# A change to a kernel

A Trainium2 kernel in raw Bass. Each change is traced through the code before it is run; then its result is given, and at the end why.

## The inputs

From the reference program:

~~~python
kernel_name = 'mk_decoder_postln_d1_seqx_r8_18f8ac'
~~~

The reference program's inputs, by name, type and shape:

~~~text
x: float32 [4, 256, 256]
ctx_1024: float32 [4, 256, 128]
L0_attn_wq: float32 [256, 256]
L0_attn_wk: float32 [256, 256]
L0_attn_wv: float32 [256, 256]
L0_attn_wo: float32 [256, 256]
L0_attn_rel_pos: float32 [127, 8]
L0_xattn_in_proj_w: float32 [256, 128]
L0_xattn_conv_w: float32 [256, 1, 4]
L0_xattn_conv_b: float32 [256]
L0_xattn_x_proj_w: float32 [40, 256]
L0_xattn_dt_proj_w: float32 [256, 8]
L0_xattn_dt_proj_b: float32 [256]
L0_xattn_A_log: float32 [256, 16]
L0_xattn_D: float32 [256]
L0_ffn_Wr: float32 [256, 4]
L0_ffn_br: float32 [4]
L0_ffn_Wg: float32 [4, 256, 1024]
L0_ffn_Wu: float32 [4, 256, 1024]
L0_ffn_Wd: float32 [4, 1024, 256]
~~~

## The kernel

This version passes the check below. Parts that the changes do not touch are left out, as marked.

~~~python
from contextlib import ExitStack
import concourse.bass as bass
from concourse import mybir
F32 = mybir.dt.float32
BF16 = mybir.dt.bfloat16
F16 = mybir.dt.float16
I32 = mybir.dt.int32
U32 = mybir.dt.uint32
ALU = mybir.AluOpType
ACT = mybir.ActivationFunctionType
AX = mybir.AxisListType
P = 128
BATCH, SEQ, DM = 4, 256, 256
TOK = BATCH * SEQ
TT = TOK // P
KT = DM // P
HEADS, DH = 32, 8
HALF = 512
DC = 128
STATES, TAPS, RANK = 16, 4, 8
PAD = TAPS - 1
PB = PAD + SEQ
TABLE = 127
ROWS = 6 * DH
QUADS = HEADS // 4
VW = DH + 1
SPREAD = 2 * SEQ - 1
EXPERTS, DFF = 4, 1024
FT = DFF // P
SLOTS = TT + EXPERTS - 1
# ... lines 31 to 34 left out
XW = DM + 4
FAR = 2048
def decoder_layer(nc, x, ctx_in, wq, wk, wv, wo, rel_pos, in_proj_w, conv_w, conv_b, x_proj_w, dt_proj_w,
                  dt_proj_b, A_log, D, Wr, br, Wg, Wu, Wd, out):
    with ExitStack() as stack:
        def sb(name, shape, dt=F32):
            return stack.enter_context(nc.sbuf_tensor(name, shape, dt))
        def sem(name):
            return stack.enter_context(nc.semaphore(name))
# ... lines 44 to 50 left out
        identf = sb("identf", [P, P])
        flip = sb("flip", [P, P], F16)
        woT = sb("woT", [P, KT, DM])
        vaug = sb("vaug", [P, TT, HEADS, VW])
        hankel = sb("hankel", [P, KT, SEQ])
        hank_hi = sb("hank_hi", [P, KT, SEQ], F16)
        hank_lo = sb("hank_lo", [P, KT, SEQ], F16)
        yT = sb("yT", [P, KT, TOK])
# ... lines 59 to 62 left out
        rstd = sb("rstd", [P, TT])
# ... lines 64 to 67 left out
        top = [0]
        def carve(cols, *shape, dt=F32, rows=P):
            a = arena[0:rows, top[0]:top[0] + cols]
            top[0] += cols
            assert top[0] <= ARENA, top[0]
            if dt != F32:
                a = a.bitcast(dt)
            if len(shape) == 2:
                a = a.rearrange("p (a b) -> p a b", a=shape[0])
# ... lines 77 to 97 stand in the diff
        xpD = carve(KT * RANK, KT, RANK)
        dtw = carve(KT * RANK, KT, RANK)
        dtwT = carve(DM, rows=RANK)
        cw = carve(KT * TAPS, KT, TAPS)
# ... lines 102 to 146 stand in the diff
        x2T = carve(KT * TOK, KT, TOK)
        x2 = carve(TT * XW, TT, XW)
        lg = carve(TT * EXPERTS, TT, EXPERTS)
# ... lines 150 to 176 left out
        top[0] = 0
        onehot = [carve(SLOTS * P // 2, dt=F16) for _ in range(TT)]
        assert top[0] <= 3 * TT * DM
        rows_s = sb("rows_s", [P, SLOTS, XW])
        top[0] = 0
# ... lines 182 to 185 left out
        hT = carve(FT * P, FT, P)
        zrow = carve(DM)
        assert top[0] <= weights_at
        ps = stack.enter_context(nc.psum_tensor("ps", [P, 8, HALF], F32))
# ... lines 190 to 193 left out
        consts = sem("consts")
        pe_fill = sem("pe_fill")
        act_evac = sem("act_evac")
        dve_evac = sem("dve_evac")
        conv_done = sem("conv_done")
        u_ready = sem("u_ready")
        split_ready = sem("split_ready")
        dbu_ready = sem("dbu_ready")
# ... lines 202 to 204 left out
        scan_in = sem("scan_in")
        bc_ready = sem("bc_ready")
        da_ready = sem("da_ready")
        scanned = sem("scanned")
        prod_ready = sem("prod_ready")
        y_added = sem("y_added")
        pe_mark = sem("pe_mark")
        act_mark = sem("act_mark")
        dve_mark = sem("dve_mark")
        dve_order = sem("dve_order")
# ... lines 215 to 221 stand in the diff
        hank_in = sem("hank_in")
        hank_ready = sem("hank_ready")
        ones_rows = sem("ones_rows")
# ... lines 225 to 230 left out
        b_scores = sem("b_scores")
        p_ready = sem("p_ready")
        pv_done = sem("pv_done")
# ... lines 234 to 253 left out
        rows_in = [sem(f"rows_in{s}") for s in range(SLOTS)]
        xs_pe = sem("xs_pe")
        xs_out = sem("xs_out")
        w_in = sem("w_in")
# ... lines 258 to 262 left out
        ht_ready = sem("ht_ready")
        y_done = sem("y_done")
        z_ready = sem("z_ready")
# ... lines 266 to 286 stand in the diff
        def _(sp):
            sp.dma_start(ctx_tok, ctx_in.rearrange("b (t p) d -> p (b t) d", p=P)).then_inc(ld_ctx, 16)
            sp.dma_start(inw, in_proj_w.rearrange("(k p) d -> p k d", p=P)).then_inc(ld_ctx, 16)
            sp.dma_start(xpw, x_proj_w).then_inc(ld_ctx, 16)
            sp.dma_start(dtw, dt_proj_w.rearrange("(k p) r -> p k r", p=P)).then_inc(ld_ctx, 16)
            sp.dma_start(cw, conv_w.rearrange("(k p) o t -> p k (o t)", p=P)).then_inc(ld_ctx, 16)
            sp.dma_start(alog, A_log.rearrange("(k p) n -> p k n", p=P)).then_inc(ld_ctx, 16)
            with nc.allow_non_contiguous_dma(reason="three short vectors"):
                sp.dma_start(cb, conv_b.rearrange("(k p) -> p k", p=P)).then_inc(ld_ctx, 16)
                sp.dma_start(dtb, dt_proj_b.rearrange("(k p) -> p k", p=P)).then_inc(ld_ctx, 16)
                sp.dma_start(dcol, D.rearrange("(k p) -> p k", p=P)).then_inc(ld_ctx, 16)
            sp.dma_start(xres[:, :, :], x.rearrange("b (t p) d -> p (b t) d", p=P)).then_inc(ld_x, 16)
# ... lines 299 to 301 left out
            sp.dma_start(relrow, rel_pos.rearrange("(o t) d -> o t d", o=1)).then_inc(ld_misc, 16)
            sp.dma_start(wr_s[:, :, :], Wr.rearrange("(k p) e -> p k e", p=P)).then_inc(ld_misc, 16)
# ... lines 304 to 306 left out
            sp.wait_ge(diag_ready, 1)
            sp.dma_start(diag_d, diag[:, 0:SPREAD]).then_inc(diag_out, 16)
            sp.wait_ge(diag_out, 16)
            for qt in range(KT):
                sp.dma_start(hankel[:, qt, :],
                             bass.AP(tensor=diag_d.tensor, offset=P * (1 - qt),
# ... lines 313 to 323 stand in the diff
                    for st, src, i in ((qst, qp_d, qi), (kst, kp_d, ki)):
                        sp.dma_start(st[b % 2][lo:lo + DH, :, :],
                                     src[i][hh * P:(hh + 1) * P, b * SEQ:(b + 1) * SEQ]
                                     .rearrange("(h d) t -> d h t", d=DH)).then_inc(stack_in[b % 2][hh], 16)
            def send_max(b):
                sp.wait_ge(m_ready, b + 1)
                for hh in range(2):
# ... lines 331 to 360 stand in the diff
            g = nc.gpsimd
            order = [0]
            def link(ins):
                order[0] += 1
                ins.then_inc(pool_order, 1)
                pool.wait_ge(pool_order, order[0])
            link(g.memset(identf[:, :], 0.0))
            g.affine_select(out=identf[:, :], in_=identf[:, :], compare_op=ALU.not_equal, fill=1.0, base=0,
                            pattern=[[-1, P]], channel_multiplier=1).then_inc(consts, 1)
            g.memset(xpB, 0.0)
            g.memset(xpC, 0.0)
            g.memset(xin[:, :, :, 0:PAD], 0.0).then_inc(consts, 1)
            link(g.memset(flip[:, :], 0.0))
            g.affine_select(out=flip[:, :], in_=flip[:, :], compare_op=ALU.not_equal, fill=1.0, base=-(P - 1),
                            pattern=[[1, P]], channel_multiplier=1)
            link(g.memset(sel, 0.0))
            for k in range(3):
# ... lines 378 to 399 stand in the diff
                   allow_small_or_imprecise_dtypes=True)
            g.iota(iota16, pattern=[[1, SLOTS * P]], base=0, channel_multiplier=0,
                   allow_small_or_imprecise_dtypes=True)
# ... lines 403 to 407 left out
            g.affine_select(out=ltri, in_=ltri, compare_op=ALU.is_gt, fill=0.0, base=0,
                            pattern=[[1, P]], channel_multiplier=-1).then_inc(consts, 1)
# ... lines 410 to 422 left out
        def _(pe):
            mm = nc.tensor.matmul
            def begin(j):
                if j >= 8:
                    wait_evac(pe, j - 8)
                return j % 8
# ... lines 429 to 460 left out
            for w in range(4):
# ... lines 462 to 467 left out
                last.then_inc(pe_fill, 1)
            wait_evac(pe, F_WT + 3)
            for w, f in ((0, F_Q), (1, F_K)):
                for m in range(KT):
                    for hf in range(2):
                        bank = begin(f + 2 * m + hf)
                        for k in range(KT):
# ... lines 475 to 480 stand in the diff
                    for k in range(KT):
# ... lines 482 to 520 stand in the diff
                hh, h0 = pair // 8, 2 * pair % 16
                if n >= 2:
                    pe.wait_ge(a_max, n - 1)
                lo = 64 * hh
                for i in range(2):
                    mm(ps[:, bank, i * SEQ:(i + 1) * SEQ], qst[b % 2][lo:lo + ROWS, h0 + i, qt * P:(qt + 1) * P],
                       kst[b % 2][lo:lo + ROWS, h0 + i, :], start=(i == 0), stop=False, skip_group_check=True)
# ... lines 528 to 556 stand in the diff
                                  prob[2 * (n % 2) + kt][:, j * SEQ:(j + 1) * SEQ],
                                  start=(kt == 0), stop=(kt == KT - 1), skip_group_check=True)
                last.then_inc(pv_done, 1)
# ... lines 560 to 571 left out
            def tail(b, step):
                qt, k = step // 4, step % 4
# ... lines 574 to 588 left out
                last.then_inc(tail_pe, 1)
            for hh in range(2):
                pe.wait_ge(stack_in[0][hh], 16 * 12)
# ... lines 592 to 610 stand in the diff
            weigh(BATCH - 1, QUADS - 1)
            for step in range(8):
                tail(BATCH - 1, step)
# ... lines 614 to 638 left out
            mm(ps[:, 6, 0:EXPERTS * TT], ones_b, oh_cols, start=True, stop=True).then_inc(count_pe, 1)
# ... lines 640 to 645 left out
            for j in range(2 * ((SLOTS + 3) // 4)):
                k, s0 = j % 2, 4 * (j // 2)
                for i in range(min(4, SLOTS - s0)):
                    pe.wait_ge(rows_in[s0 + i], 16)
                    last = nc.tensor.transpose(ps[:, j, i * P:(i + 1) * P],
# ... lines 651 to 664 stand in the diff
                for f in range(FT):
                    last = nc.tensor.transpose(ps[:, 4 + f // 4, (f % 4) * P:(f % 4 + 1) * P],
                                               hcur[:, f * P:(f + 1) * P], identf[:, :])
                last.then_inc(ht_pe, 1)
            def down(s, e):
# ... lines 670 to 676 stand in the diff
                return pe.value_load(e_int[0:1, bass.ds(s, 1)], min_val=0, max_val=EXPERTS - 1)
            gate_up(0, expert_of(0))
            turn_h(0)
# ... lines 680 to 685 left out
        def _(act):
            A = nc.scalar.activation
            def filled(j):
                act.wait_ge(pe_fill, j + 1)
                return j % 8
# ... lines 691 to 696 left out
            for k in range(KT):
                for hf in range(2):
                    bank = filled(F_XIN + 2 * k + hf)
                    A(xin[:, k, 2 * hf:2 * hf + 2, PAD:PB], ps[:, bank, :].rearrange("p (b l) -> p b l", b=2),
                      ACT.Copy).then_inc(act_evac, 1)
            for k in range(KT):
                for hf in range(2):
                    bank = filled(F_XT + 2 * k + hf)
                    A(xT[:, k, hf * HALF:(hf + 1) * HALF], ps[:, bank, :], ACT.Copy).then_inc(act_evac, 1)
            for w in range(4):
                bank = filled(F_WT + w)
                dst = wT[:, w * KT:(w + 1) * KT, :] if w < 3 else woT[:, :, :]
                A(dst.rearrange("p k o -> p (k o)"), ps[:, bank, :], ACT.Copy).then_inc(act_evac, 1)
# ... lines 710 to 733 stand in the diff
                    cols = slice(hf * HALF, (hf + 1) * HALF)
# ... lines 735 to 759 stand in the diff
                act.wait_ge(x2t_pe, j + 1)
                A(x2T[:, j // 2, (j % 2) * HALF:(j % 2 + 1) * HALF], ps[:, j, :], ACT.Copy).then_inc(x2t_out, 1)
            act.wait_ge(logit_dve, 1)
            A(ex, lg, ACT.Exp).then_inc(gate_exp, 1)
            for j in range(2 * ((SLOTS + 3) // 4)):
# ... lines 765 to 767 left out
                A(xsT[:, k, s0 * P:s0 * P + w], ps[:, j, 0:w], ACT.Copy).then_inc(xs_out, 1)
            act.wait_ge(xs_out, 6)
            def take_x(s):
                A(xcur, xsT[:, :, bass.ds(s * P, P)], ACT.Copy).then_inc(xcur_ready, 1)
# ... lines 772 to 793 left out
        def _(dve):
            v = nc.vector
            order = [0]
            def link(ins):
                order[0] += 1
                ins.then_inc(dve_order, 1)
                dve.wait_ge(dve_order, order[0])
# ... lines 801 to 813 left out
            lo = SEQ - 64
# ... lines 815 to 817 left out
            v.tensor_copy(diag[:, SPREAD:SPREAD + 1], diag[:, 0:1]).then_inc(diag_ready, 1)
            for k in range(KT):
                dve.wait_ge(act_evac, F_XIN + 2 * k + 1)
                o = ta[:, k, :].rearrange("p (b l) -> p b l", b=BATCH)
                link(v.tensor_scalar(o, xin[:, k, :, PAD:PB], cw[:, k, PAD:TAPS], cb[:, k:k + 1], ALU.mult, ALU.add))
                for j in range(PAD):
                    ins = v.scalar_tensor_tensor(out=o, in0=xin[:, k, :, j:j + SEQ], scalar=cw[:, k, j:j + 1],
                                                 in1=o, op0=ALU.mult, op1=ALU.add)
                    if j < PAD - 1:
# ... lines 827 to 846 stand in the diff
            for k in range(KT):
                dve.wait_ge(sp_exp, k + 1)
                link(v.tensor_scalar_mul(tb[:, k, :], spt[:, k, :], LOG1P[-1]))
                for c in LOG1P[-2::-1]:
# ... lines 851 to 887 stand in the diff
                                ps[:, n % 2, :].rearrange("p (h k) -> p h k", h=2), axis=AX.X,
                                op=ALU.max).then_inc(a_max, 1)
# ... lines 890 to 897 stand in the diff
                misc[0] += 1
                dve.wait_ge(tail_pe, misc[0])
            def put_max(b):
# ... lines 901 to 904 left out
                dve.sem_inc(m_ready, 1)
                dve.sem_inc(tail_dve, 1)
            def tail(b, step):
                qt, k = step // 4, step % 4
                misc_filled()
                if k < 2:
                    quad = ps[:, 7, :].rearrange("p (h c) -> p h c", c=32)
                    link(v.reciprocal(rcp.rearrange("p (h o) -> p h o", o=1), quad[:, :, DH:VW]))
                    v.tensor_tensor(ctxn[:, k * P:(k + 1) * P].rearrange("p (h d) -> p h d", d=DH),
                                    quad[:, :, 0:DH],
                                    rcp.rearrange("p (h o) -> p h o", o=1).broadcast_to([P, 16, DH]),
                                    ALU.mult).then_inc(tail_dve, 1)
                elif k == 2:
                    v.tensor_copy(ctxnT.rearrange("p k t -> p (k t)"), ps[:, 7, 0:DM]).then_inc(tail_dve, 1)
                else:
                    t = 2 * b + qt
                    v.tensor_tensor(xres[:, t, :], xres[:, t, :], ps[:, 7, 0:DM], ALU.add).then_inc(tail_dve, 1)
# ... lines 922 to 924 left out
            for qd in range(QUADS):
                for unit in a_units(0, qd):
                    maxima(*unit)
# ... lines 928 to 939 stand in the diff
            copy_context(BATCH - 1, QUADS - 1)
            for step in range(8):
                tail(BATCH - 1, step)
# ... lines 943 to 954 left out
            def normalise(dst):
                inverse_root()
                for t in range(TT):
                    link(v.tensor_scalar(dst(t), xres[:, t, :], mv[:, t, 0:1], rstd[:, t:t + 1], ALU.subtract,
                                         ALU.mult))
# ... lines 960 to 965 stand in the diff
                                      yT[:, k, :].rearrange("p (b l) -> p b l", b=BATCH), ALU.mult)
                link(ins)
            dve.sem_inc(gated_ready, 1)
# ... lines 969 to 1004 left out
            for e in range(EXPERTS):
                link(v.tensor_tensor_scan(out=incl[:, e, :], data0=ones32[:, 0:TT], data1=total[:, e, :],
                                          initial=0.0, op0=ALU.mult, op1=ALU.add))
# ... lines 1008 to 1084 left out
~~~

## The check

Each version is built for the chip and then run in the instruction-level simulator with its race detector on. The run must end, and the outputs must be finite and agree with the reference within bounds. A version can fail by a data race, a semaphore race, a deadlock, NaN or inf, wrong values, a read of memory that it has not written, or a refusal by the build. The simulator fills memory that was never written with NaN and refuses most reads of bytes that still belong to an earlier tile.

## Change 1, to the kernel above

~~~diff
--- before.py
+++ after.py
@@ -77,21 +77,45 @@
             if len(shape) == 3:
                 a = a.rearrange("p (a b c) -> p a b c", a=shape[0], b=shape[1])
             return a
-        qst = [carve(HEADS // 2 * SEQ // 2, HEADS // 2, SEQ, dt=BF16) for _ in range(2)]
-        kst = [carve(HEADS // 2 * SEQ // 2, HEADS // 2, SEQ, dt=BF16) for _ in range(2)]
+        stacks = [carve(HEADS // 2 * SEQ // 2, HEADS // 2, SEQ, dt=BF16) for _ in range(4)]
+        qst, kst = stacks[0::2], stacks[1::2]
         stacks_top = top[0]
-        q_s = carve(KT * TOK, KT, TOK)
-        k_s = carve(KT * TOK, KT, TOK)
-        parts = [carve(KT * TOK // 2, KT, TOK, dt=BF16) for _ in range(3)]
-        work_top = top[0]
+        prob = [carve(4 * SEQ) for _ in range(4)]
+        ctxS = [carve(QUADS * SEQ, QUADS, SEQ) for _ in range(2)]
+        ctxn = carve(DM)
+        ctxnT = carve(KT * P, KT, P)
+        negm = [carve(2 * HEADS, 2, HEADS) for _ in range(2)]
+        negmT = carve(SEQ // 2, dt=BF16, rows=HEADS)
+        rcp = carve(16)
+        acol = carve(KT * STATES, KT, STATES)
+        weights_at = stacks_top + 4096 + 4096 + 1024
+        assert top[0] <= weights_at
+        top[0] = weights_at
+        wg_s = carve(EXPERTS * KT * DFF)
+        wu_s = carve(EXPERTS * KT * DFF)
+        wd_s = carve(EXPERTS * FT * DM)
+        weights_end = top[0]
+        late_at = weights_at + EXPERTS * KT * DFF + 2 * KT * DFF
+        top[0] = late_at
+        dts = carve(KT * TOK, KT, TOK)
+        dtu_at = top[0]
+        dtu = carve(KT * TOK, KT, TOK)
+        bc3 = carve(TOK, 2, TOK, dt=BF16, rows=96)
+        sel = carve(STATES * P // 2, STATES, P, dt=BF16, rows=96)
+        tiles_at = top[0]
+        dA = [carve(HALF, KT, SEQ) for _ in range(4)]
+        dBu = [carve(HALF, KT, SEQ) for _ in range(2)]
+        hst = [carve(HALF, KT, SEQ) for _ in range(2)]
+        prod = [carve(HALF, KT, SEQ) for _ in range(4)]
+        assert top[0] <= weights_end
+        top[0] = stacks_top // 2
+        w_raw = carve(4 * KT * DM, 4 * KT, DM)
         ctx_tok = carve(TT * DC, TT, DC)
         ctxT = carve(TOK)
-        w_raw = carve(4 * KT * DM, 4 * KT, DM)
-        wT = carve(3 * KT * DM, 3 * KT, DM)
-        inw = carve(KT * DC, KT, DC)
-        inwT = carve(DM)
-        work_end = top[0]
-        xT = carve(KT * TOK, KT, TOK)
+        top[0] = stacks_top
+        parts = [[carve(KT * TOK // 2, KT, TOK, dt=BF16) for _ in range(3)] for _ in range(2)]
+        relrow = carve(TABLE * DH, TABLE, DH, rows=1)
+        diag = carve(SPREAD + 1, rows=1)
         xpw = carve(DM, rows=RANK + 2 * STATES)
         xpB = carve(KT * 96, KT, 96)
         xpC = carve(KT * 96, KT, 96)
@@ -102,45 +126,27 @@
         cb = carve(KT)
         dtb = carve(KT)
         alog = carve(KT * STATES, KT, STATES)
-        acol = carve(KT * STATES, KT, STATES)
         dcol = carve(KT)
-        xin_at = top[0]
+        assert top[0] <= weights_at - 256
+        top[0] = weights_at
         xin = carve(KT * BATCH * PB, KT, BATCH, PB)
         u = carve(KT * TOK, KT, TOK)
         ta = carve(KT * TOK, KT, TOK)
-        tb_at = top[0]
         tb = carve(KT * TOK, KT, TOK)
-        dts = carve(KT * TOK, KT, TOK)
+        bcf = carve(2 * TOK, 2, TOK, rows=96)
         dtlow = carve(TOK, rows=RANK)
-        bc3 = carve(TOK, 2, TOK, dt=BF16, rows=96)
-        sel = carve(STATES * P // 2, STATES, P, dt=BF16, rows=96)
-        relrow = carve(TABLE * DH, TABLE, DH, rows=1)
-        diag = carve(SPREAD + 1, rows=1)
-        top[0] = xin_at
+        assert top[0] <= late_at
+        top[0] = weights_at
         spt = carve(KT * TOK, KT, TOK)
-        top[0] = tb_at
-        bct = [carve(TOK, 2, TOK, dt=BF16, rows=96) for _ in range(2)]
-        top[0] = work_top
-        dA = [carve(HALF, 2, SEQ) for _ in range(4)]
-        dBu = [carve(HALF) for _ in range(2)]
-        hst = [carve(HALF) for _ in range(2)]
-        prod = [carve(HALF) for _ in range(4)]
-        assert top[0] <= work_end
-        top[0] = stacks_top
-        prob = [carve(4 * SEQ) for _ in range(4)]
-        ctxS = [carve(QUADS * SEQ, QUADS, SEQ) for _ in range(2)]
-        ctxn = carve(DM)
-        ctxnT = carve(KT * P, KT, P)
-        negm = [carve(2 * HEADS, 2, HEADS) for _ in range(2)]
-        negmT = carve(SEQ // 2, dt=BF16, rows=HEADS)
-        rcp = carve(16)
-        attn_end = top[0]
-        top[0] = stacks_top + 4096 + 4096 + 1024
-        assert attn_end <= top[0]
-        wg_s = carve(KT * EXPERTS * DFF, KT, EXPERTS * DFF)
-        wu_s = carve(KT * EXPERTS * DFF, KT, EXPERTS * DFF)
-        wd_s = carve(FT * EXPERTS * DM, FT, EXPERTS * DM)
-        weights_at = stacks_top + 4096 + 4096 + 1024
+        top[0] = dtu_at
+        wT = carve(3 * KT * DM, 3 * KT, DM)
+        inw = carve(KT * DC, KT, DC)
+        inwT = carve(DM)
+        assert top[0] <= dtu_at + KT * TOK
+        top[0] = tiles_at
+        rest = [carve(KT * TOK, KT, TOK) for _ in range(2)]
+        xT = carve(KT * TOK, KT, TOK)
+        assert top[0] <= weights_end
         top[0] = 0
         sg = carve(TT * DM, TT, DM)
         gated = carve(TT * DM, TT, DM)
@@ -215,7 +221,7 @@
         act_order = sem("act_order")
         pool_order = sem("pool_order")
         mixer_done = sem("mixer_done")
-        part_ready = sem("part_ready")
+        part_ready = [[sem(f"part_ready{n}{i}") for i in range(3)] for n in range(2)]
         part_out = [sem(f"part_out{i}") for i in range(3)]
         diag_ready = sem("diag_ready")
         diag_out = sem("diag_out")
@@ -266,21 +272,24 @@
         row_ready = sem("row_ready")
         out_done = sem("out_done")
         block = stack.enter_context(nc.Block())
-        F_CTX, F_INW, F_DTW, F_XIN, F_XT, F_WT, F_Q, F_K, F_V, F_B, F_C, F_LOW, F_DT = \
-            0, 2, 3, 4, 8, 12, 16, 20, 24, 28, 30, 32, 34
+        F_CTX, F_INW, F_DTW, F_XIN, F_XT, F_WT, F_Q, F_K, F_LOW, F_DT, F_V, F_B, F_C = \
+            0, 2, 3, 4, 8, 12, 16, 20, 24, 26, 30, 34, 36
         FILLS = 38
+        DVE_FILLS = [F_INW] + list(range(F_Q, F_LOW))
         N_CTX = 9 * 16
         def wait_evac(eng, j):
-            if j == F_INW:
-                eng.wait_ge(dve_evac, 1)
+            if j in DVE_FILLS:
+                eng.wait_ge(dve_evac, DVE_FILLS.index(j) + 1)
             else:
-                eng.wait_ge(act_evac, j + 1 - (j > F_INW))
+                eng.wait_ge(act_evac, j + 1 - sum(i < j for i in DVE_FILLS))
         def a_units(b, qd):
             if b >= BATCH:
                 return []
             per = {0: range(0, 4), 1: range(4, 8), 2: range(8, 12), 3: range(12, 16),
                    4: range(16, 22), 5: range(22, 28), 6: range(28, 32), 7: ()}[qd]
             return [(b, i // 2, i % 2, b * 32 + i) for i in per]
+        def quarter(units, i):
+            return units[len(units) * i // 4:len(units) * (i + 1) // 4]
         QKC = [(0, 0), (1, 0), (2, 0), (0, 1), (1, 1), (0, 2)]
         SCALE = float(DH) ** -0.5
         @block.sync
@@ -313,11 +322,10 @@
                                      ap=[[1, P], [1, SEQ]])).then_inc(hank_in, 16)
             for n, dst in enumerate((qp_d, kp_d)):
                 for i in range(3):
-                    sp.wait_ge(part_ready, 3 * n + i + 1)
-                    sp.dma_start(dst[i].rearrange("(m p) t -> p m t", p=P), parts[i]).then_inc(part_out[i], 16)
+                    sp.wait_ge(part_ready[n][i], 4 if i == 0 else 1)
+                    sp.dma_start(dst[i].rearrange("(m p) t -> p m t", p=P), parts[n][i]).then_inc(part_out[i], 16)
             for i in range(3):
                 sp.wait_ge(part_out[i], 32)
-            sp.wait_ge(ones_rows, 2)
             def load_stack(b, hh):
                 for c, (qi, ki) in enumerate(QKC):
                     lo = 64 * hh + DH * c
@@ -331,30 +339,34 @@
                     sp.dma_start(qst[b % 2][64 * hh + ROWS:64 * hh + ROWS + 1, :, :],
                                  negmT[16 * hh:16 * hh + 16, :]).then_inc(m_in, 16)
             for b in range(2):
+                sp.wait_ge(ones_rows, b + 1)
                 for hh in range(2):
                     load_stack(b, hh)
             send_max(0)
-            chunks = [(w, e, k) for w, src in ((wg_s, Wg), (wu_s, Wu)) for e in range(EXPERTS) for k in [src]]
-            chunks += [(wd_s, e, Wd) for e in range(EXPERTS)]
-            sp.wait_ge(mixer_done, 1)
-            def load_weights():
-                dst, e, src = chunks.pop(0)
-                width = DM if dst is wd_s else DFF
-                sp.dma_start(dst[:, :, e * width:(e + 1) * width],
-                             src[e].rearrange("(k p) f -> p k f", p=P)).then_inc(w_in, 16)
+            sp.wait_ge(scan_in, 1)
+            sp.wait_ge(split_ready, BATCH)
+            def load_gate_up(dst, src, e):
+                for k in range(KT):
+                    sp.dma_start(dst[:, (e * KT + k) * DFF:(e * KT + k + 1) * DFF],
+                                 src[e, k * P:(k + 1) * P, :]).then_inc(w_in, 16)
+            early = [(wg_s, Wg, e) for e in range(EXPERTS)] + [(wu_s, Wu, e) for e in range(2)]
             for b in range(BATCH):
                 for hh in range(2):
                     if b + 2 < BATCH:
-                        sp.wait_ge(b_scores, 2 * (QUADS * b + 4 * (hh + 1)))
+                        sp.wait_ge(b_scores, 4 * (QUADS * b + 4 * (hh + 1)))
                         load_stack(b + 2, hh)
-                    load_weights()
+                    if early:
+                        load_gate_up(*early.pop(0))
                 if b + 1 < BATCH:
                     send_max(b + 1)
-                load_weights()
+            sp.wait_ge(y_added, STATES * BATCH)
+            for e in range(2, EXPERTS):
+                load_gate_up(wu_s, Wu, e)
+            for e in range(EXPERTS):
+                sp.dma_start(wd_s[:, e * FT * DM:(e + 1) * FT * DM].rearrange("p (k f) -> p k f", k=FT),
+                             Wd[e].rearrange("(k p) f -> p k f", p=P)).then_inc(w_in, 16)
             sp.wait_ge(x2_full, 1)
             sp.dma_start(x2_d.rearrange("(t p) c -> p t c", p=P), x2).then_inc(x2_out, 16)
-            for s in range(SLOTS):
-                pass
             sp.wait_ge(out_done, 16 * SLOTS)
         @block.gpsimd
         def _(pool):
@@ -378,22 +390,33 @@
                 link(g.affine_select(out=sel, in_=sel, compare_op=ALU.not_equal, fill=1.0, base=-32 * k,
                                      pattern=[[-1, STATES], [0, P]], channel_multiplier=1))
             g.memset(vaug[:, :, :, DH:VW], 1.0)
-            g.memset(rows_s[:, :, :], 0.0)
+            link(g.memset(rows_s[:, :, :], 0.0))
             for buf in range(2):
-                g.memset(kst[buf], 1.0).then_inc(ones_rows, 1)
-            g.memset(rstd[:, :], 0.0).then_inc(consts, 1)
-            for n, (src, evac) in enumerate(((q_s, F_Q), (k_s, F_K))):
-                wait_evac(pool, evac + 3)
-                for i in range(3):
-                    if n:
-                        pool.wait_ge(part_out[i], 16)
-                    g.tensor_copy(parts[i], src).then_inc(part_ready, 1)
-                    if i < 2:
-                        pool.wait_ge(part_ready, 3 * n + i + 1)
-                        link(g.tensor_tensor(src, src, parts[i], ALU.subtract))
-            pool.wait_ge(pe_fill, F_B)
-            for i in range(4):
-                g.memset(prod[i], 0.0).then_inc(prod_ready, 1)
+                if buf:
+                    pool.wait_ge(pe_fill, F_Q)
+                for lo in (32, 96):
+                    ins = g.memset(kst[buf][lo:lo + 32, :, :], 1.0)
+                    link(ins)
+                pool.sem_inc(ones_rows, 1)
+                if buf == 0:
+                    pool.sem_inc(consts, 1)
+            for b in range(BATCH):
+                cols = slice(b * SEQ, (b + 1) * SEQ)
+                if b % 2 == 0:
+                    wait_evac(pool, F_C + b // 2)
+                link(g.tensor_copy(bc3[:, :, cols], bcf[:, :, cols]))
+                link(g.tensor_tensor(bcf[:, :, cols], bcf[:, :, cols], bc3[:, :, cols], ALU.subtract))
+                link(g.tensor_copy(bc3[32:64, :, cols], bcf[32:64, :, cols]))
+                link(g.tensor_copy(bc3[64:96, :, cols], bcf[64:96, :, cols]))
+                link(g.tensor_tensor(bc3[64:96, :, cols], bcf[64:96, :, cols], bc3[64:96, :, cols], ALU.subtract))
+                pool.sem_inc(split_ready, 1)
+            for m in range(STATES * BATCH):
+                b = m // STATES
+                pool.wait_ge(prod_ready, m + 1)
+                y = yT[:, :, b * SEQ:(b + 1) * SEQ]
+                if m:
+                    pool.wait_ge(y_added, m)
+                g.tensor_tensor(y, y, prod[m % 4], ALU.add).then_inc(y_added, 1)
             pool.wait_ge(x1_ready, 1)
             g.iota(thr, pattern=[[P, TT]], base=0, channel_multiplier=0, allow_small_or_imprecise_dtypes=True)
             g.iota(slot_no, pattern=[[1, SLOTS]], base=0, channel_multiplier=0,
@@ -475,6 +498,21 @@
                             last = mm(ps[:, bank, :], wT[:, w * KT + k, m * P:(m + 1) * P],
                                       xT[:, k, hf * HALF:(hf + 1) * HALF], start=(k == 0), stop=(k == KT - 1))
                         last.then_inc(pe_fill, 1)
+            pe.wait_ge(u_ready, KT)
+            def project_u(f, w, rows):
+                for hf in range(2):
+                    bank = begin(f + hf)
+                    for k in range(KT):
+                        last = mm(ps[0:rows, bank, :], w[:, k, :], u[:, k, hf * HALF:(hf + 1) * HALF],
+                                  start=(k == 0), stop=(k == KT - 1))
+                    last.then_inc(pe_fill, 1)
+            project_u(F_LOW, xpD, RANK)
+            wait_evac(pe, F_LOW + 1)
+            for k in range(KT):
+                for hf in range(2):
+                    bank = begin(F_DT + 2 * k + hf)
+                    mm(ps[:, bank, :], dtwT[:, k * P:(k + 1) * P], dtlow[:, hf * HALF:(hf + 1) * HALF],
+                       start=True, stop=True).then_inc(pe_fill, 1)
             for j in range(4):
                 bank = begin(F_V + j)
                 for t in range(2):
@@ -482,39 +520,19 @@
                         last = mm(ps[:, bank, t * DM:(t + 1) * DM], xT[:, k, (2 * j + t) * P:(2 * j + t + 1) * P],
                                   wT[:, 2 * KT + k, :], start=(k == 0), stop=(k == KT - 1))
                 last.then_inc(pe_fill, 1)
-            pe.wait_ge(u_ready, KT)
-            for f, w, rows in ((F_B, xpB, 96), (F_C, xpC, 96), (F_LOW, xpD, RANK)):
-                for hf in range(2):
-                    bank = begin(f + hf)
-                    for k in range(KT):
-                        last = mm(ps[0:rows, bank, :], w[:, k, :], u[:, k, hf * HALF:(hf + 1) * HALF],
-                                  start=(k == 0), stop=(k == KT - 1))
-                    last.then_inc(pe_fill, 1)
-            wait_evac(pe, F_LOW + 1)
-            for k in range(KT):
-                for hf in range(2):
-                    bank = begin(F_DT + 2 * k + hf)
-                    mm(ps[:, bank, :], dtwT[:, k * P:(k + 1) * P], dtlow[:, hf * HALF:(hf + 1) * HALF],
-                       start=True, stop=True).then_inc(pe_fill, 1)
-            pe.wait_ge(act_evac, FILLS - 1)
-            pe.wait_ge(prod_ready, 4)
-            for i in range(4):
-                mm(ps[:, i, :], identf[:, :], prod[i], start=True, stop=True,
-                   skip_group_check=True).then_inc(y_added, 1)
-            pe.wait_ge(split_ready, 1)
-            with pe.Fori(0, STATES) as n:
-                for hf in range(2):
-                    pe.wait_ge(prod_ready, n * 4 + 2 * hf + 2)
-                    pe.sem_inc(pe_mark, 1)
-                    for i in range(2):
-                        last = mm(ps[:, 4 + 2 * i + hf, :], sel[:, bass.ds(n, 1), :].rearrange("r o m -> r (o m)"),
-                                  bc3[:, i, hf * HALF:(hf + 1) * HALF], start=True, stop=True)
-                    last.then_inc(bc_ready, 1)
-                for i in range(4):
-                    pe.wait_ge(prod_ready, n * 4 + 4 + i + 1)
-                    mm(ps[:, i, :], identf[:, :], prod[i], start=False, stop=True,
-                       skip_group_check=True).then_inc(y_added, 1)
-            pe.wait_ge(mixer_done, 1)
+            project_u(F_B, xpB, 96)
+            project_u(F_C, xpC, 96)
+            wait_evac(pe, FILLS - 1)
+            def spread(m):
+                b, n = m // STATES, m % STATES
+                if m >= 2:
+                    pe.wait_ge(prod_ready, m - 1)
+                if n == 0:
+                    pe.wait_ge(split_ready, b + 1)
+                for i in range(2):
+                    last = mm(ps[:, 4 + m % 2, i * SEQ:(i + 1) * SEQ], sel[:, n, :],
+                              bc3[:, i, b * SEQ:(b + 1) * SEQ], start=True, stop=True)
+                last.then_inc(bc_ready, 1)
             pe.wait_ge(hank_ready, 1)
             def scores_a(b, pair, qt, n):
                 bank = n % 2
@@ -528,29 +546,28 @@
                 mm(ps[:, bank, :].rearrange("p (h k) -> p h k", h=2), flip[:, :],
                    hank_hi[:, qt:qt + 1, :].broadcast_to([P, 2, SEQ]), start=False, stop=True,
                    skip_group_check=True).then_inc(a_scores, 1)
-            def scores_b(b, qd, kt):
-                n = 2 * (QUADS * b + qd) + kt
+            def scores_b(b, qd, kt, pr):
+                n = 4 * (QUADS * b + qd) + 2 * kt + pr
                 if n >= 2:
                     pe.wait_ge(p_ready, n - 1)
                 hh, h0 = qd // 4, 4 * qd % 16
                 lo, hi = 64 * hh, 64 * hh + ROWS + 1
-                for pr in range(2):
-                    bank = 2 + 2 * (n % 2) + pr
-                    for i in range(2):
-                        h = h0 + 2 * pr + i
-                        mm(ps[:, bank, i * SEQ:(i + 1) * SEQ], kst[b % 2][lo:hi, h, kt * P:(kt + 1) * P],
-                           qst[b % 2][lo:hi, h, :], start=(i == 0), stop=False, skip_group_check=True)
-                    view = ps[:, bank, :].rearrange("p (h q) -> p h q", h=2)
-                    for part in (hank_hi, hank_lo):
-                        for qt in range(KT):
-                            last = mm(view[:, :, qt * P:(qt + 1) * P], part[:, qt, kt * P:(kt + 1) * P],
-                                      flip[:, :].rearrange("p (o k) -> p o k", o=1).broadcast_to([P, 2, P]),
-                                      start=False, stop=True, skip_group_check=True)
+                bank = 2 + n % 2
+                for i in range(2):
+                    h = h0 + 2 * pr + i
+                    mm(ps[:, bank, i * SEQ:(i + 1) * SEQ], kst[b % 2][lo:hi, h, kt * P:(kt + 1) * P],
+                       qst[b % 2][lo:hi, h, :], start=(i == 0), stop=False, skip_group_check=True)
+                view = ps[:, bank, :].rearrange("p (h q) -> p h q", h=2)
+                for part in (hank_hi, hank_lo):
+                    for qt in range(KT):
+                        last = mm(view[:, :, qt * P:(qt + 1) * P], part[:, qt, kt * P:(kt + 1) * P],
+                                  flip[:, :].rearrange("p (o k) -> p o k", o=1).broadcast_to([P, 2, P]),
+                                  start=False, stop=True, skip_group_check=True)
                 last.then_inc(b_scores, 1)
             def weigh(b, qd):
                 n = QUADS * b + qd
                 pe.wait_ge(pv_out, n + 1)
-                pe.wait_ge(p_ready, 2 * n + 2)
+                pe.wait_ge(p_ready, 4 * n + 4)
                 for kt in range(KT):
                     for j in range(4):
                         last = mm(ps[32 * j:32 * j + VW, 6, 0:SEQ], vaug[:, 2 * b + kt, 4 * qd + j, :],
@@ -592,19 +609,23 @@
                 for unit in [u_ for qd in range(QUADS) for u_ in a_units(0, qd) if u_[1] // 8 == hh]:
                     scores_a(*unit)
             turn_max(0)
+            spread(0)
             for b in range(BATCH):
                 pe.wait_ge(m_in, 32 * (b + 1))
                 for qd in range(QUADS):
                     if qd in (0, 4) and b + 1 < BATCH:
                         pe.wait_ge(stack_in[(b + 1) % 2][qd // 4], 16 * 12 * ((b + 1) // 2 + 1))
-                    for unit in a_units(b + 1, qd):
-                        scores_a(*unit)
-                    for kt in range(KT):
-                        scores_b(b, qd, kt)
+                    for i in range(4):
+                        m = 2 * (QUADS * b + qd) + i // 2 + 1
+                        if i % 2 == 0 and m < STATES * BATCH:
+                            spread(m)
+                        for unit in quarter(a_units(b + 1, qd), i):
+                            scores_a(*unit)
+                        scores_b(b, qd, i // 2, i % 2)
+                        if i == 1 and (b or qd):
+                            weigh(b - (qd == 0), (qd - 1) % QUADS)
                     if qd == 7 and b + 1 < BATCH:
                         turn_max(b + 1)
-                    if b or qd:
-                        weigh(b - (qd == 0), (qd - 1) % QUADS)
                     if b and qd >= 1:
                         for step in ([qd - 1] if qd < 7 else [6, 7]):
                             tail(b - 1, step)
@@ -651,14 +672,14 @@
                                                rows_s[:, s0 + i, k * P:(k + 1) * P], identf[:, :])
                 last.then_inc(xs_pe, 1)
             pe.wait_ge(xs_out, 6)
-            pe.wait_ge(w_in, 16 * 12)
+            pe.wait_ge(w_in, 16 * 20)
             def gate_up(s, e):
                 pe.wait_ge(xcur_ready, s + 1)
                 for w, b0 in ((wg_s, 0), (wu_s, 2)):
                     for fh in range(2):
                         for k in range(KT):
                             last = mm(ps[:, b0 + fh, :], xcur[:, k, :],
-                                      w[:, k, bass.ds(e * DFF + fh * HALF, HALF)], start=(k == 0), stop=(k == KT - 1))
+                                      w[:, bass.ds((e * KT + k) * DFF + fh * HALF, HALF)], start=(k == 0), stop=(k == KT - 1))
                 last.then_inc(gu_done, 1)
             def turn_h(s):
                 pe.wait_ge(h_ready, s + 1)
@@ -670,7 +691,7 @@
                 pe.wait_ge(ht_ready, s + 1)
                 pe.wait_ge(z_ready, s + 1)
                 for f in range(FT):
-                    last = mm(ps[:, 6, 0:DM], hT[:, f, :], wd_s[:, f, bass.ds(e * DM, DM)], start=(f == 0),
+                    last = mm(ps[:, 6, 0:DM], hT[:, f, :], wd_s[:, bass.ds((e * FT + f) * DM, DM)], start=(f == 0),
                               stop=(f == FT - 1))
                 last.then_inc(y_done, 1)
             def expert_of(s):
@@ -710,24 +731,18 @@
             for k in range(KT):
                 act.wait_ge(conv_done, k + 1)
                 A(u[:, k, :], ta[:, k, :], ACT.Silu).then_inc(u_ready, 1)
-            for f, dst, sc in ((F_Q, q_s, SCALE), (F_K, k_s, 1.0)):
+            for n, (f, sc) in enumerate(((F_Q, SCALE), (F_K, 1.0))):
                 for m in range(KT):
                     for hf in range(2):
                         bank = filled(f + 2 * m + hf)
-                        A(dst[:, m, hf * HALF:(hf + 1) * HALF], ps[:, bank, :], ACT.Copy,
-                          scale=sc).then_inc(act_evac, 1)
-            for j in range(4):
-                bank = filled(F_V + j)
-                A(vaug[:, 2 * j:2 * j + 2, :, 0:DH].rearrange("p t h d -> p (t h) d"),
-                  ps[:, bank, :].rearrange("p (h d) -> p h d", d=DH), ACT.Copy).then_inc(act_evac, 1)
-            act.wait_ge(u_ready, KT)
-            for i, f in enumerate((F_B, F_C)):
-                for hf in range(2):
-                    bank = filled(f + hf)
-                    A(ta[0:96, i, hf * HALF:(hf + 1) * HALF], ps[0:96, bank, :], ACT.Copy).then_inc(act_evac, 1)
+                        A(parts[n][0][:, m, hf * HALF:(hf + 1) * HALF], ps[:, bank, :], ACT.Copy,
+                          scale=sc).then_inc(part_ready[n][0], 1)
             for hf in range(2):
                 bank = filled(F_LOW + hf)
                 A(dtlow[:, hf * HALF:(hf + 1) * HALF], ps[0:RANK, bank, :], ACT.Copy).then_inc(act_evac, 1)
+            for n in range(2):
+                act.wait_ge(dve_evac, 1 + 4 * (n + 1))
+                A(parts[n][1], rest[n], ACT.Copy).then_inc(part_ready[n][1], 1)
             for k in range(KT):
                 for hf in range(2):
                     bank = filled(F_DT + 2 * k + hf)
@@ -735,25 +750,36 @@
                     A(spt[:, k, cols], ps[:, bank, :], ACT.Abs, bias=dtb[:, k:k + 1]).then_inc(act_order, 1)
                     A(dts[:, k, cols], ps[:, bank, :], ACT.Relu, bias=dtb[:, k:k + 1]).then_inc(act_evac, 1)
             A(acol, alog, ACT.Exp).then_inc(a_exp, 1)
-            act.wait_ge(act_order, 4)
-            for k in range(KT):
+            for k in range(KT):
+                act.wait_ge(act_order, 2 * k + 2)
                 A(spt[:, k, :], spt[:, k, :], ACT.Exp, scale=-1.0).then_inc(sp_exp, 1)
+            act.wait_ge(consts, 3)
+            for j in range(4):
+                bank = filled(F_V + j)
+                A(vaug[:, 2 * j:2 * j + 2, :, 0:DH].rearrange("p t h d -> p (t h) d"),
+                  ps[:, bank, :].rearrange("p (h d) -> p h d", d=DH), ACT.Copy).then_inc(act_evac, 1)
+            for i, f in enumerate((F_B, F_C)):
+                for hf in range(2):
+                    bank = filled(f + hf)
+                    A(bcf[:, i, hf * HALF:(hf + 1) * HALF], ps[0:96, bank, :], ACT.Copy).then_inc(act_evac, 1)
+            def decay(m):
+                b, n = m // STATES, m % STATES
+                act.wait_ge(scanned, m + 1 if m >= 4 else 4)
+                for k in range(KT):
+                    A(dA[m % 4][:, k, 1:SEQ], dts[:, k, b * SEQ + 1:(b + 1) * SEQ], ACT.Exp,
+                      scale=acol[:, k, n:n + 1]).then_inc(da_ready, 1)
             act.wait_ge(scan_in, 1)
-            with act.Fori(0, STATES) as n:
-                for i in range(4):
-                    hf, k = i // 2, i % 2
-                    act.wait_ge(scanned, n * 4 + i + 1)
-                    act.sem_inc(act_mark, 1)
-                    dt3 = dts[:, k, :].rearrange("p (b l) -> p b l", b=BATCH)
-                    A(dA[i][:, :, 1:SEQ], dt3[:, 2 * hf:2 * hf + 2, 1:SEQ], ACT.Exp,
-                      scale=acol[:, k, bass.ds(n, 1)]).then_inc(da_ready, 1)
-            act.wait_ge(mixer_done, 1)
-            for n in range(2 * QUADS * BATCH):
+            decay(0)
+            decay(1)
+            for n in range(4 * QUADS * BATCH):
+                slot, kt, pr = n // 4, n // 2 % 2, n % 2
                 act.wait_ge(b_scores, n + 1)
-                if n >= 4:
-                    act.wait_ge(pv_done, n // 2 - 1)
-                b0 = 2 + 2 * (n % 2)
-                A(prob[n % 4], ps[:, b0:b0 + 2, :].rearrange("p b c -> p (b c)"), ACT.Exp).then_inc(p_ready, 1)
+                if slot >= 2:
+                    act.wait_ge(pv_done, slot - 1)
+                A(prob[2 * (slot % 2) + kt][:, pr * HALF:(pr + 1) * HALF], ps[:, 2 + n % 2, :],
+                  ACT.Exp).then_inc(p_ready, 1)
+                if n % 2 == 0 and n // 2 + 2 < STATES * BATCH:
+                    decay(n // 2 + 2)
             act.wait_ge(x1_ready, 1)
             A(sg, xres[:, :, :], ACT.Silu).then_inc(sg_ready, 1)
             for j in range(4):
@@ -827,20 +853,23 @@
                         link(ins)
                     else:
                         ins.then_inc(conv_done, 1)
+            for n, (f, sc) in enumerate(((F_Q, SCALE), (F_K, 1.0))):
+                for i in range(4):
+                    m, cols = i // 2, slice(i % 2 * HALF, (i % 2 + 1) * HALF)
+                    dve.wait_ge(part_ready[n][0], i + 1)
+                    v.scalar_tensor_tensor(out=rest[n][:, m, cols], in0=ps[:, (f + i) % 8, :], scalar=sc,
+                                           in1=parts[n][0][:, m, cols], op0=ALU.mult,
+                                           op1=ALU.subtract).then_inc(dve_evac, 1)
             dve.wait_ge(hank_in, 32)
             link(v.tensor_copy(hank_hi[:, :, :], hankel[:, :, :]))
             v.tensor_tensor(hank_lo[:, :, :], hankel[:, :, :], hank_hi[:, :, :],
                             ALU.subtract).then_inc(hank_ready, 1)
-            dve.wait_ge(act_evac, F_C + 1)
-            both = ta[0:96, :, :]
-            link(v.tensor_copy(bct[0], both))
-            v.tensor_copy(bc3[0:32, :, :], bct[0][0:32, :, :])
-            link(v.tensor_tensor(both, both, bct[0], ALU.subtract))
-            link(v.tensor_copy(bct[1], both))
-            v.tensor_copy(bc3[32:64, :, :], bct[1][32:64, :, :])
-            link(v.tensor_tensor(both, both, bct[1], ALU.subtract))
-            link(v.tensor_copy(bc3[64:96, :, :], ta[64:96, :, :]))
-            dve.sem_inc(split_ready, 1)
+            for k in range(KT):
+                dve.wait_ge(u_ready, k + 1)
+                v.tensor_scalar_mul(yT[:, k, :], u[:, k, :], dcol[:, k:k + 1])
+            for n in range(2):
+                dve.wait_ge(part_ready[n][1], 1)
+                v.tensor_tensor(parts[n][2], rest[n], parts[n][1], ALU.subtract).then_inc(part_ready[n][2], 1)
             dve.wait_ge(a_exp, 1)
             v.tensor_scalar_mul(acol, acol, -1.0)
             dve.wait_ge(act_evac, FILLS - 1)
@@ -851,37 +880,33 @@
                     link(v.scalar_tensor_tensor(out=tb[:, k, :], in0=tb[:, k, :], scalar=c, in1=spt[:, k, :],
                                                 op0=ALU.add, op1=ALU.mult))
                 link(v.tensor_tensor(dts[:, k, :], dts[:, k, :], tb[:, k, :], ALU.add))
-            dtu = ta
+            dve.wait_ge(pe_fill, F_B)
             link(v.tensor_tensor(dtu, dts, u, ALU.mult))
             for i in range(4):
                 v.memset(dA[i][:, :, 0:1], 0.0).then_inc(scanned, 1)
-            dve.sem_inc(scan_in, 1)
-            with dve.Fori(0, STATES) as n:
-                for hf in range(2):
-                    cols = slice(hf * HALF, (hf + 1) * HALF)
-                    dve.wait_ge(bc_ready, n * 2 + hf + 1)
-                    for k in range(KT):
-                        v.tensor_tensor(dBu[k], dtu[:, k, cols], ps[:, 4 + hf, :], ALU.mult).then_inc(dbu_ready, 1)
-                    for k in range(KT):
-                        i = 2 * hf + k
-                        dve.wait_ge(dbu_ready, n * 4 + i + 1)
-                        dve.wait_ge(da_ready, n * 4 + i + 1)
-                        v.tensor_tensor_scan(out=hst[k], data0=dA[i].rearrange("p b l -> p (b l)"), data1=dBu[k],
-                                             initial=0.0, op0=ALU.mult, op1=ALU.add).then_inc(scanned, 1)
-                    for k in range(KT):
-                        i = 2 * hf + k
-                        dve.wait_ge(scanned, n * 4 + 4 + i + 1)
-                        dve.wait_ge(y_added, n * 4 + i + 1)
-                        v.tensor_tensor(prod[i], hst[k], ps[:, 6 + hf, :], ALU.mult).then_inc(prod_ready, 1)
-            dve.wait_ge(y_added, 4 * STATES + 4)
-            for i in range(4):
-                hf, k = i // 2, i % 2
-                cols = slice(hf * HALF, (hf + 1) * HALF)
-                link(v.scalar_tensor_tensor(out=yT[:, k, cols], in0=u[:, k, cols], scalar=dcol[:, k:k + 1],
-                                            in1=ps[:, i, :], op0=ALU.mult, op1=ALU.add))
             link(v.memset(ps[:, 6, :], 0.0))
             dve.sem_inc(pv_out, 1)
-            dve.sem_inc(mixer_done, 1)
+            dve.sem_inc(scan_in, 1)
+            def inject(m):
+                b = m // STATES
+                dve.wait_ge(bc_ready, m + 1)
+                v.tensor_tensor(dBu[m % 2], dtu[:, :, b * SEQ:(b + 1) * SEQ],
+                                ps[:, 4 + m % 2, 0:SEQ].rearrange("p (o l) -> p o l", o=1)
+                                .broadcast_to([P, KT, SEQ]), ALU.mult).then_inc(dbu_ready, 1)
+            def scan(m):
+                flat = "p k l -> p (k l)"
+                dve.wait_ge(dbu_ready, m + 1)
+                dve.wait_ge(da_ready, 2 * m + 2)
+                v.tensor_tensor_scan(out=hst[m % 2].rearrange(flat), data0=dA[m % 4].rearrange(flat),
+                                     data1=dBu[m % 2].rearrange(flat), initial=0.0, op0=ALU.mult,
+                                     op1=ALU.add).then_inc(scanned, 1)
+            def read_out(m):
+                dve.wait_ge(scanned, m + 5)
+                if m >= 4:
+                    dve.wait_ge(y_added, m - 3)
+                v.tensor_tensor(prod[m % 4], hst[m % 2],
+                                ps[:, 4 + m % 2, SEQ:2 * SEQ].rearrange("p (o l) -> p o l", o=1)
+                                .broadcast_to([P, KT, SEQ]), ALU.mult).then_inc(prod_ready, 1)
             def maxima(b, pair, qt, n):
                 dve.wait_ge(a_scores, n + 1)
                 v.tensor_reduce(negm[b % 2][:, qt, 2 * pair:2 * pair + 2],
@@ -890,8 +915,6 @@
             def copy_context(b, qd):
                 n = QUADS * b + qd
                 dve.wait_ge(pv_done, n + 1)
-                if qd == 0 and b:
-                    pass
                 v.tensor_copy(ctxS[b % 2][:, qd, :], ps[:, 6, 0:SEQ]).then_inc(pv_out, 1)
             misc = [0]
             def misc_filled():
@@ -928,12 +951,20 @@
             put_max(0)
             for b in range(BATCH):
                 for qd in range(QUADS):
-                    for unit in a_units(b + 1, qd):
-                        maxima(*unit)
+                    for i in range(4):
+                        m = 2 * (QUADS * b + qd) + i // 2
+                        if i % 2 == 0:
+                            inject(m)
+                        for unit in quarter(a_units(b + 1, qd), i):
+                            maxima(*unit)
+                        if i % 2 == 0:
+                            scan(m)
+                        else:
+                            read_out(m)
+                        if i == 1 and (b or qd):
+                            copy_context(b - (qd == 0), (qd - 1) % QUADS)
                     if qd == 7 and b + 1 < BATCH:
                         put_max(b + 1)
-                    if b or qd:
-                        copy_context(b - (qd == 0), (qd - 1) % QUADS)
                     if b and qd >= 1:
                         for step in ([qd - 1] if qd < 7 else [6, 7]):
                             tail(b - 1, step)
@@ -960,6 +991,7 @@
             normalise(lambda t: xres[:, t, :])
             dve.sem_inc(x1_ready, 1)
             dve.wait_ge(sg_ready, 1)
+            dve.wait_ge(y_added, STATES * BATCH)
             for k in range(KT):
                 ins = v.tensor_tensor(gated[:, k * BATCH:(k + 1) * BATCH, :],
                                       sg.rearrange("p (b k) l -> p k b l", k=KT)[:, k],
~~~

### Trace

1. Hunks in order.
- Carving: `stacks` in four; `parts[n][i]`, `rest`, `bcf`, `wT`, `xT`, `dts`, `dtu`, `bc3`, `sel`, `dA`, `dBu`, `hst`, `prod` and the weights are re-placed in `arena`.
- Semaphores: `part_ready` becomes a 2x3 list.
- Fill numbers: new order, new `DVE_FILLS`, new `wait_evac`, `quarter`.
- SP: part stores, `ones_rows` wait, 20 weight DMAs with waits on `scan_in`, `split_ready`, `y_added`.
- Pool: `kst` memsets, the `bc3` split, the 64 additions into `yT`.
- PE: LOW and DT fills before V, then B and C; `spread(m)` in banks 4 and 5; `scores_b` in banks 2 and 3; flat weight slices.
- ACT: Q/K evacuation raises `part_ready`; `rest` copies; V and B/C evacuated later; `decay(m)`.
- DVE: `rest` subtractions on `dve_evac`, `yT` seeding, `dtu`, `inject`/`scan`/`read_out`, and a late wait on `y_added`.

2. Arena addresses in columns. The stacks take 4 x 2048 = 8192. `prob` ends at 12288, `ctxS` at 16384, and the small tiles add 256+256+128+128+16+32 = 816, giving 17200, below `weights_at` = 17408. The weights end at 17408 + 3 x 8192 = 41984, the same end as before. From `late_at` = 29696: `dts` 31744, `dtu` 33792, `bc3` 34816, `sel` 35840, `dA` 37888, `dBu` 38912, `hst` 39936, `prod` 41984, equal to `weights_end`. All asserts formed here hold.

3. Overlays at the start. `w_raw`, `ctx_tok`, `ctxT` lie at 4096 to 8192, over `qst[1]` and `kst[1]`. Does the `kst[1]` memset destroy them? Pool does `pool.wait_ge(pe_fill, F_Q)`, 16, so fills 0 to 15, the last readers of those three, are complete. `load_stack(1, .)` waits `ones_rows` 2, behind that memset. Closed.

4. `parts` at 8192 to 14336 against `prob` and `ctxS`. The stacks load only after each `part_out[i]` reaches 32, and `prob` is written after scores that need the stacks. `relrow`, `diag`, `xpw` and the small vectors run to 16838, below `negm` at 16896. Ordered.

5. `wT`, `inw`, `inwT` occupy 31744 to 33792, over `dtu`. The DVE write of `dtu` follows `dve.wait_ge(pe_fill, F_B)`, 34, so the V fills 30 to 33 are done. `rest[0]` under `dA` was read by ACT before `part_ready[0][1]`, and DVE waited on that. `xT` under `prod` was last read by V. These orders hold.

6. Fill accounting. `DVE_FILLS` is `[3]` plus 16 to 23, nine entries. For a fill that ACT evacuates the target is `j + 1 - sum(i < j ...)`. Trips: j = 15 gives 16 - 1 = 15; j = 25 gives 26 - 9 = 17; j = 29 gives 21; j = 33 gives 25; j = 37 gives 38 - 9 = 29. A DVE fill such as 16 asks `dve_evac` 2, and 23 asks 9. The PE order Q 16, K 20, LOW 24, DT 26, V 30, B 34, C 36 matches the numbers.

7. `act_evac` increments on ACT. Before the change, the passing total had to satisfy `FILLS - 1` = 37: 3 from CTX and DTW, 4 XIN, 4 XT, 4 WT, 8 Q/K, 4 V, 4 B/C, 2 LOW, 4 DT = 37. So the left-out evacuations account for exactly 3. After the change the Q/K activations end in `.then_inc(part_ready[n][0], 1)` instead of `act_evac`. The new total is 3+4+4+4+2+4+4+4 = 29. The Abs activations raise `act_order`, not `act_evac`.

8. Who still waits for the old total? PE now uses `wait_evac(pe, FILLS - 1)`, which asks 29 and is right. The DVE hunk, however, ends with unchanged lines:
`dve.wait_ge(a_exp, 1)`, `v.tensor_scalar_mul(acol, acol, -1.0)`, `dve.wait_ge(act_evac, FILLS - 1)`.
`FILLS` stays 38, so this wait asks `act_evac` >= 37. Is the line possibly removed in a gap between hunks? The hunk covers old lines 827 to 846: 3 context, 4 context, 10 removed and 3 context make 20, so this wait is line 846 and is kept. The next loop follows it directly.

9. Could another increment lift the counter from 29 to 37? The remaining ACT work in program order is `decay(0)` behind `act.wait_ge(scan_in, 1)`. `scan_in` is raised by DVE only after the loop, `dtu` and the `dA` memsets, all behind the wait for 37. The later ACT activations printed raise `da_ready`, `p_ready`, `sg_ready`, `x2t_out` and others. Anything in the left-out ACT tail is behind the `scan_in` wait on the same stream. So DVE waits for 37, and ACT, which alone does these evacuations, stops at 29 waiting for DVE.

10. Progress up to that point. DVE's earlier waits: `part_ready[n][0]` up to 4, `hank_in` 32, `u_ready` 2, `part_ready[n][1]` 1. ACT's waits `dve_evac` 5 and 9 are met by 1 + 4 and 1 + 8. `act_order` 2 and 4 are met. V, B and C are evacuated, so ACT reaches `scan_in` and no earlier cycle cuts in. SP stops at `send_max(0)` waiting for `m_ready`, and PE stops in the score stream at `a_max`.

11. Early faults that would come first. Q/K `rest` reads PSUM banks `(f + i) % 8` after ACT's evacuation of that bank, through `part_ready[n][0]`, and PE refills a bank only after `dve_evac`, so ACT and DVE do not share a bank at once. The DVE instruction has one PSUM tensor, as the Trainium skill's PSUM page requires. In the changed code Pool works on SBUF, not PSUM (`bcf`, `bc3`, `kst`, `yT`, `prod`), consistent with its having no PSUM access. The `kst` memsets start at partitions 32 and 96. The `bc3` partition slices 32:64 and 64:96 keep input and output on the same quadrants.

12. `bcf` is written by ACT before Pool's `wait_evac(pool, F_C + b // 2)`: j = 36 asks 28 and j = 37 asks 29, both reachable. The last halves of B and C are included. No data fault appears before the stall.

13. Weighing: the layout, fill order and overlays checked here hold, while the unchanged DVE wait for 37 meets a counter whose last value is 29, on every schedule. Nothing printed fails before it. The forecast is that the engines stop there for ever.

Verdict before the run: it deadlocks (chance of passing: 3 in 100).

### Result

The version deadlocked.

~~~text
DeadlockException: Deadlock detected!
simulate(): machine quiescent with 41 timeline(s) still parked — deadlock:
  core 0 I-140: parked on SemWait { wait: SyncWait { sync_type: semaphore, id: 149, ant_name: Some("m_ready"), wait_mode: sem_ge_imm, wait_value: Some(1), wait_reg: None }, receive_overhead_ns: 0 }
  core 0 I-320: parked on SemWait { wait: SyncWait { sync_type: semaphore, id: 119, ant_name: Some("prod_ready"), wait_mode: sem_ge_imm, wait_value: Some(1), wait_reg: None }, receive_overhead_ns: 35 }
  core 0 I-3500: parked on SemWait { wait: SyncWait { sync_type: semaphore, id: 115, ant_name: Some("scan_in"), wait_mode: sem_ge_imm, wait_value: Some(1), wait_reg: None }, receive_overhead_ns: 4 }
  core 0 I-4195: parked on SemWait { wait: SyncWait { sync_type: semaphore, id: 106, ant_name: Some("act_evac"), wait_mode: sem_ge_imm, wait_value: Some(37), wait_reg: None }, receive_overhead_ns: 11 }
  core 0 I-748: parked on SemWait { wait: SyncWait { sync_type: semaphore, id: 147, ant_name: Some("a_max"), wait_mode: sem_ge_imm, wait_value: Some(1), wait_reg: None }, receive_overhead_ns: 29 }
[cut]
~~~

## Trying a fix

Step 8 names the fault: parked I-4195 wants `act_evac` 37, and by step 7 that counter ends at 29; I-3500, parked on `scan_in`, is step 9's circle. The repair must count only ACT's evacuations, V included, because bank 6 is cleared afterwards. The message is cut.

~~~diff
--- before.py
+++ after.py
@@ -873,5 +873,5 @@
             dve.wait_ge(a_exp, 1)
             v.tensor_scalar_mul(acol, acol, -1.0)
-            dve.wait_ge(act_evac, FILLS - 1)
+            wait_evac(dve, FILLS - 1)
             for k in range(KT):
                 dve.wait_ge(sp_exp, k + 1)
~~~

`wait_evac` asks 38 - 9 = 29, which ACT reaches before its `scan_in` wait, so `scan_in` can follow. The full total also covers fill 30, at count 22, before `ps[:, 6, :]` is cleared; stopping at the DT fills, at 21, would not. The interleaved scan and scores then run for the first time, and a second fault there is the main risk. Their printed counts and overlays agree, so a pass is likelier than not. Chance of passing: 82 in 100.

The patched version passed the check.

The run confirms that 29 is reachable, and the check finds no second fault behind the stall; the patched version was not run on a chip. The patch cures the fault but orders more than needed: the softplus loop needs only count 21, so its overlap with the V, B and C evacuations is given up. For the edited wait, "V included" is too strong: it could be `wait_evac(dve, F_DT + 3)`, count 21, if `wait_evac(dve, F_V)`, count 22, stood directly before the `ps[:, 6, :]` memset to cover fill 30.

## Why change 1 failed

The rule comes from the code: a wait on `act_evac` is met only if the increments that still name this counter reach its value. In the passing kernel the eight Q and K evacuations raised `act_evac` too, so `FILLS - 1` was its full total, and the same wait also kept the bank 6 memset behind ACT's read of that bank. A chip would hang too, since the count is never reached.

The trace in hindsight. The forecast was right, and steps 7 to 9 decided it. One detail is false: step 6 gives `DVE_FILLS` as `[3]` plus 16 to 23, but `F_INW` is 2 (3 is `F_DTW`), so the list is `[2]` plus 16 to 23; it still has nine entries, and none of the targets computed there changes. Step 7 rests on left-out lines for the first 3 evacuations; it inferred them from the passing total. The message does not print the counter's value, but the patched version, which waits for 29, runs to the end, so at least 29 is reached. The message bears out step 10: SP, PE and ACT are parked where that step and step 9 put them. It also shows `prod_ready` 1 unmet, so Pool had finished its split, as step 12 held. The overlays of steps 3 to 5 are borne out by the patched version passing in the simulator.

To carry over. When a change moves increments from one semaphore to another, recount the old semaphore's final value, and which increment each smaller count now stands for, and compare both with every kept wait, including those written from a constant such as `FILLS - 1`. If such a wait is lowered, check which later accesses, here the bank 6 memset, it had also been covering.
